# A change to a kernel

A Trainium2 kernel in raw Bass. Each change is traced through the code before it is run; then its result is given, and at the end why.

## The inputs

From the reference program:

~~~python
kernel_name = 'mk_vit_tower_postln_d1_tok_img256_r4_67c5bc'
~~~

The reference program's inputs, by name, type and shape:

~~~text
x: float32 [64, 64, 64, 64]
L0_tok_ln_q_w: float32 [64]
L0_tok_ln_q_b: float32 [64]
L0_tok_Wq: float32 [64, 64]
L0_tok_ln_kv_w: float32 [64]
L0_tok_ln_kv_b: float32 [64]
L0_tok_Wkv: float32 [128, 64]
L0_tok_proj_w: float32 [64, 64]
L0_tok_proj_b: float32 [64]
L0_attn_a: float32 [64]
L0_attn_W_B: float32 [64, 64]
L0_attn_b_B: float32 [64]
L0_attn_W_C: float32 [64, 64]
L0_attn_b_C: float32 [64]
L0_attn_W_D: float32 [64, 64]
L0_attn_b_D: float32 [64]
L0_ffn_sW1: float32 [64, 64]
L0_ffn_sb1: float32 [64]
L0_ffn_sW2: float32 [64, 128]
L0_ffn_sb2: float32 [128]
L0_ffn_sW3: float32 [128, 64]
L0_ffn_sb3: float32 [64]
L0_ffn_eW1: float32 [4, 64, 128]
L0_ffn_eb1: float32 [4, 128]
L0_ffn_eW2: float32 [4, 128, 64]
L0_ffn_eb2: float32 [4, 64]
L0_ffn_eW3: float32 [4, 64, 64]
L0_ffn_eb3: float32 [4, 64]
L0_ffn_gW: float32 [64, 4]
L0_ffn_gb: float32 [4]
~~~

## The kernel

This version passes the check below. Parts that the changes do not touch are left out, as marked.

~~~python
from contextlib import ExitStack
import numpy as np
import concourse.bass as bass
from concourse import mybir
ALU = mybir.AluOpType
ACT = mybir.ActivationFunctionType
AX = mybir.AxisListType
F32 = mybir.dt.float32
F32R = mybir.dt.float32r
P = 128
B, C, H, W = 64, 64, 64, 64
S = 4
# ... lines 13 to 15 left out
HW = (H // S) * (W // S)
PAIRS = B // 2
# ... lines 18 to 20 left out
CH = 512
NJ = PX // CH
E = 4
# ... lines 24 to 28 left out
ITERS = PAIRS // 2
G = 2 * HW // P
K_ONES, K_CEN, K_EYE, K_IND, K_AVG, K_PATCH, K_UP, K_EPS, K_SEL, K_END = 0, 128, 256, 384, 448, 512, 576, 592, 593, 1105
# ... lines 32 to 35 left out
W1 = R_GW - R_EW1
# ... lines 37 to 43 left out
N_PIECE = HP // CH
STORE = 4 * 16
N_RES = 4
def shape_constants():
    k = np.zeros((P, K_END), np.float32)
    blocks = np.kron(np.eye(2), np.ones((C, C))) / C
    k[:, K_ONES:K_CEN] = blocks
    k[:, K_CEN:K_EYE] = np.eye(P) - blocks
    k[:, K_EYE:K_IND] = np.eye(P)
# ... lines 53 to 57 left out
    for p in range(P):
        for b in range(2):
            k[p, K_PATCH + 32 * b + 16 * b + (p % W) // S] = 1.0
    for e in range(E):
        for f in range(E):
            k[:, K_UP + E * e + f] = float(f >= e)
    k[:, K_EPS] = EPS
    for m in range(2):
        for q in range(2):
            for h in range(2):
                for at in (0, LOW):
                    cols = K_SEL + (2 * q + m) * P + C * h
                    k[at + E * m + 2 * q + h, cols:cols + C] = 1.0
    return k
def build(nc, t):
    ctx = ExitStack()
    with ctx:
        def sb(name, *shape):
            return ctx.enter_context(nc.sbuf_tensor("sb_" + name, list(shape), F32))
        def sem(name):
            return ctx.enter_context(nc.semaphore(name))
        banks = [ctx.enter_context(nc.psum_tensor(f"bank{i}", [P, CH], F32)) for i in range(8)]
        arena = sb("arena", P, NF * 2 * PX)
        hT = sb("hT", P, PAIRS * HW)
        const = sb("const", P, K_END)
        xsq = sb("xsq", P, 2, PX)
        prodk = sb("prodk", P, 2, PX)
        sum16 = sb("sum16", P, 2 * PT)
        means = sb("means", P, NF, 2, 2 * PT)
        qbuf = sb("qbuf", P, 2, 2, PT, S)
        qstat = sb("qstat", P, 2 * PT)
        qrstd = sb("qrstd", P, 2 * PT)
        qraw = sb("qraw", P, 2 * PT)
        vstat = sb("vstat", P, CH)
        rstd = sb("rstd", P, CH)
        score = sb("score", P, CH)
        wgt = sb("wgt", P, CH)
        smx = sb("smx", P, 32)
        smxs = sb("smxs", P, 32 * S)
# ... lines 97 to 103 stand in the diff
        scaled = prodk[:, 0, 0:3 * P]
        wqkv = sb("wqkv", P, 3, P)
        bqkv = sb("bqkv", P, 4)
        indbk = sb("indbk", P, 64)
        rest_w = sb("rest_w", P, R_END)
        sv = sb("sv", P, N_SV)
        cz = sb("cz", P, L + 1, 2)
# ... lines 111 to 122 stand in the diff
        vecs = tok_w[:, T_VEC:T_END]
        wssm = rest_w[:, R_SSM:R_EW1].rearrange("p (a n) -> p a n", a=3)
        w1 = rest_w[:, R_EW1:R_GW]
        gw = rest_w[:, R_GW:R_SW3]
        sw3 = rest_w[:, R_SW3:R_EW2]
        ew2 = rest_w[:, R_EW2:R_EW3].rearrange("p (e n) -> p e n", e=E)
        ew3 = rest_w[:, R_EW3:R_GB].rearrange("p (q n) -> p q n", q=2)
        gbias = rest_w[:, R_GB:R_EB]
        ebias = rest_w[:, R_EB:R_END]
        def vec(n):
            return vecs[:, n:n + 1]
        ones64 = const[:, K_ONES:K_CEN]
        centre = const[:, K_CEN:K_EYE]
        eye = const[:, K_EYE:K_IND]
        eps = const[:, K_EPS:K_EPS + 1]
        one = const[:, K_UP + E - 1:K_UP + E]
        def ind(b):
            return const[:, K_IND + 32 * b:K_IND + 32 * b + 32]
        def patch(b):
            return const[:, K_PATCH + 32 * b:K_PATCH + 32 * b + 32]
        def avg(b):
            return const[:, K_AVG + 32 * b:K_AVG + 32 * b + 32]
        x = arena[:, :].rearrange("p (m b n) -> p m b n", m=NF, b=2)
        const_in = sem("const_in")
        tok_in = sem("tok_in")
        rest_in = sem("rest_in")
        coefs = sem("coefs")
        x_in = [sem(f"x_in{m}") for m in range(NF)]
        weights_scaled = sem("weights_scaled")
        setup_mm = sem("setup_mm")
        weights_centred = sem("weights_centred")
        biases_ready = sem("biases_ready")
        row_pairs_added = sem("row_pairs_added")
        rows_added = sem("rows_added")
        half_rows_added = sem("half_rows_added")
        patch_summed = sem("patch_summed")
        mean_taken = sem("mean_taken")
        q_moments_mm = sem("q_moments_mm")
# ... lines 161 to 205 left out
        chunk_fixed = [sem(f"chunk_fixed{h}") for h in range(2)]
        mixed_mm = sem("mixed_mm")
        gelu_ready = sem("gelu_ready")
        silu_ready = sem("silu_ready")
        residual_ready = sem("residual_ready")
        centred_mm = sem("centred_mm")
        centred_squared = sem("centred_squared")
        norm_variance_mm = sem("norm_variance_mm")
        norm_log_ready = sem("norm_log_ready")
        norm_rstd_ready = sem("norm_rstd_ready")
        normed_ready = sem("normed_ready")
        logits_mm = sem("logits_mm")
        logits_copied = sem("logits_copied")
        logits_turned = sem("logits_turned")
        logits_biased = sem("logits_biased")
        logits_max = sem("logits_max")
        logits_shifted = sem("logits_shifted")
        logits_exp = sem("logits_exp")
        logits_sum = sem("logits_sum")
        logits_inverse = sem("logits_inverse")
        gates_ready = sem("gates_ready")
        gates_compared = sem("gates_compared")
        ties_found = sem("ties_found")
        ties_counted = sem("ties_counted")
        wins_ready = sem("wins_ready")
        rank_ready = sem("rank_ready")
        gate_max = sem("gate_max")
        gates_shifted = sem("gates_shifted")
        gates_exp = sem("gates_exp")
        picked = sem("picked")
        picked_sum = sem("picked_sum")
        picked_inverse = sem("picked_inverse")
        routing_ready = sem("routing_ready")
        routing_turned = sem("routing_turned")
        ring_mm = sem("ring_mm")
        taken = [sem(f"taken{r}") for r in range(5)]
        weights_rounded = sem("weights_rounded")
        weights_split = sem("weights_split")
# ... lines 244 to 249 stand in the diff
        route_cleared = sem("route_cleared")
        out_rows_mm = sem("out_rows_mm")
        out_squared = sem("out_squared")
        out_square_sum = sem("out_square_sum")
        out_log_ready = sem("out_log_ready")
        out_rstd_ready = sem("out_rstd_ready")
        out_ready = sem("out_ready")
        stored = [sem(f"stored{i}") for i in range(2)]
        def count(value):
            return max(value, 0) if isinstance(value, int) else value
        def pipeline(eng, step, total):
            lead, tail = NF, NF
            for n in range(lead):
                step(n, n % NF)
            with eng.Fori(1, (total - tail) // NF) as k:
                for m in range(NF):
                    step(k * NF + m, m)
            for n in range(total - tail, total):
                step(n, n % NF)
        ring = banks[0:3]
        bank_s, bank_sq, bank_mu, bank_ag, bank_t = banks[3:8]
        drive_banks = (bank_sq, bank_mu)
        RING_K, RING_P, RING_V = 1, 9, 10
        mix = arena[:, :]
        pos = [0]
        def cut(n):
            a = mix[:, pos[0]:pos[0] + n]
            pos[0] += n
            return a
        h2 = cut(2 * CH).rearrange("p (i n) -> p i n", i=2)
        sq3 = cut(CH)
        ln3 = cut(CH)
        h1s = cut(CH)
        h1e = cut(8 * CH).rearrange("p (m e n) -> p m e n", m=2, e=E)
        h2s = cut(2 * CH).rearrange("p (m n) -> p m n", m=2)
        h2e = cut(4 * CH).rearrange("p (m q n) -> p m q n", m=2, q=2)
        h2w = cut(4 * CH).rearrange("p (m q n) -> p m q n", m=2, q=2)
        ysum = cut(CH)
        ysq = cut(CH)
        out_t = cut(2 * CH).rearrange("p (i a n) -> p i a n", i=2, a=2)
# ... lines 290 to 303 left out
        vel = xsq[:, 0, 0:CH]
        zin = xsq[:, 0, 2 * CH:3 * CH]
        vin = xsq[:, 0, 3 * CH:4 * CH]
        ctmp = xsq[:, 1, 0:2 * PAIRS]
        def chunk(a, n):
            return a.rearrange("p (n k) -> p n k", k=CH)[:, n, :]
        def at(h, j):
            return slice(h * HP + j * HS, h * HP + (j + 1) * HS)
        def piece(h, n, size=CH):
            return slice(h * HP + n * size, h * HP + (n + 1) * size)
        def tokens_at(h, n, steps):
            return hT[:, h * HP:(h + 1) * HP].rearrange("p (n j) -> p j n", j=L)[:, n * steps:(n + 1) * steps]
        def tokens_of(g):
            return slice((g // 2) * HW + g % 2, (g // 2 + 1) * HW, 2)
        bank_cen, bank_var, bank_base = banks[3], banks[4], banks[5]
        mix_ring = banks[0:3] + banks[6:8]
        RING = len(mix_ring)
        K_SHARED, K_SPREAD, K_SUM, USES = 13, 15, 19, 20
        def relu(eng, i, k):
# ... lines 323 to 332 left out
            bank, done = mix_ring[k % RING], taken[k % RING]
            if k % RING == 2:
                eng.tensor_scalar(dst, bank[:, :], bias, 0.0, ALU.add, ALU.max).then_inc(done, 1)
            else:
                eng.activation(dst, bank[:, :], ACT.Relu, bias=bias).then_inc(done, 1)
        def patch_sums(eng, u, m):
            eng.wait_ge(x_in[m], (u - m) * 8 + 32)
            rows = x[:, m, :, :].rearrange("p b (h s n) -> p (b h) s n", s=S, n=W)
            out = [rows2[:, i, :].rearrange("p (h n) -> p h n", n=W) for i in range(2)]
            eng.wait_ge(patch_summed, u)
            for i in range(2):
                eng.tensor_tensor(out[i], rows[:, :, 2 * i], rows[:, :, 2 * i + 1], ALU.add).then_inc(row_pairs_added, 1)
# ... lines 345 to 353 left out
        def low(eng, i, p, m):
            eng.wait_ge(high_ready, 2 * i + m + 1)
            rows, other = slice(C * m, C * m + C), slice(C - C * m, P - C * m)
            eng.tensor_tensor(parts[other, m, :], h2[rows, p], parts[rows, m, :].bitcast(F32),
                              ALU.subtract).then_inc(low_ready, 1)
# ... lines 359 to 362 left out
        def mixture(eng, step):
            for i in range(2):
                step(i, i)
            with eng.Fori(1, ITERS // 2 - 1) as k:
                for p in range(2):
                    step(2 * k + p, p)
            for i in range(ITERS - 2, ITERS):
# ... lines 370 to 372 left out
        block = ctx.enter_context(nc.Block())
        @block.sync
        def _(sp):
            def load(u, m):
                sp.wait_ge(values_mm, count((u - NF) * 8 + 8))
# ... lines 378 to 383 left out
            sp.dma_start(const[:, :], t["const"]).then_inc(const_in, 16)
# ... lines 385 to 391 left out
                sp.wait_ge(out_ready, i + 1)
                for a in range(2):
                    for m in range(2):
                        sp.dma_start(t["out"][2 * i + a, m].rearrange("(k f) c -> k f c", f=2),
                                     out_t[:, p, a].rearrange("p (f m c) -> p f m c", f=2, m=2)[:, :, m]
                                     ).then_inc(stored[p], 16)
            with sp.Fori(0, ITERS // 2) as k:
                for p in range(2):
                    store(2 * k + p, p)
            for p in range(2):
                sp.wait_ge(stored[p], STORE * (ITERS // 2))
        @block.gpsimd
        def _(pool):
            def softmax(u):
                sc = score[:, :].rearrange("p (h s n) -> p h s n", h=2, s=S)
                wg = wgt[:, :].rearrange("p (h s n) -> p h s n", h=2, s=S)
                def spread(a):
                    return a[:, :].rearrange("p (h n) -> p h n", h=2)[:, :, None, :].to_broadcast([P, 2, S, W])
                pool.wait_ge(scores_scaled, u + 1)
                pool.wait_ge(bias_term_ready, u + 1)
                pool.tensor_tensor(sc, sc, spread(cbias), ALU.add).then_inc(scores_biased, 1)
                pool.wait_ge(score_max_spread, u + 1)
                pool.tensor_tensor(sc, sc, spread(smxs), ALU.subtract).then_inc(scores_shifted, 1)
                pool.wait_ge(scores_exp, u + 1)
                pool.wait_ge(weights_turned, u)
                pool.tensor_tensor(wgt[:, :], score[:, :], rstd[:, :], ALU.mult).then_inc(weights_raw, 1)
                pool.wait_ge(weights_raw, u + 1)
                pool.wait_ge(inverse_sum_ready, u + 1)
                pool.tensor_tensor(wg, wg, spread(srz), ALU.mult).then_inc(weights_ready, 1)
            patch_sums(pool, 1, 1)
            softmax(0)
            def step(n, m):
                if not isinstance(n, int) or n + 2 < UNITS:
                    patch_sums(pool, n + 2, (m + 2) % NF)
                if not isinstance(n, int) or n + 1 < UNITS:
                    softmax(n + 1)
            pipeline(pool, step, UNITS)
            pool.wait_ge(rest_in, 16)
# ... lines 430 to 437 stand in the diff
                pool.wait_ge(ring_mm, count(USES * i - USES + K_SPREAD))
                for m in range(2):
                    rows = slice(C * m, C * m + C)
                    pool.tensor_tensor(parts_s[rows, m, :], h1s[rows], one[rows].to_broadcast([C, CH]),
                                       ALU.mult).then_inc(shared_high, 1)
                for m in range(2):
                    rows, other = slice(C * m, C * m + C), slice(C - C * m, P - C * m)
# ... lines 445 to 456 stand in the diff
            act.preload_act_table_set("natural_log_exp_and_others")
            def take_means(u, m):
                act.wait_ge(patch_summed, u + 1)
                act.activation(means[:, m, 0, :], sum16[:, :], ACT.Copy, scale=1.0 / N_PIX).then_inc(mean_taken, 1)
                act.activation(means[:, m, 1, :], sum16[:, :], ACT.Square, scale=1.0 / N_PIX).then_inc(mean_taken, 1)
            def q_rstd(u):
                act.wait_ge(q_moments_mm, u + 1)
                act.wait_ge(q_log_ready, u)
                act.activation(qstat[:, :], bank_sq[:, 0:2 * PT], ACT.Square).then_inc(q_mean_squared, 1)
                act.wait_ge(q_variance_ready, u + 1)
                act.activation(qstat[:, :], qstat[:, :], ACT.Ln, bias=eps).then_inc(q_log_ready, 1)
                act.wait_ge(q_log_ready, u + 1)
                act.wait_ge(q_scaled, u)
                act.activation(qrstd[:, :], qstat[:, :], ACT.Exp, scale=-0.5).then_inc(q_rstd_ready, 1)
            def query(u, m):
                act.wait_ge(q_scaled, u + 1)
                act.wait_ge(bias_term_mm, count(u - 1))
                act.wait_ge(keys_times_q, count(8 * u - 8))
                act.activation(qbuf[:, m % 2].rearrange("p b n t -> p (b n) t"),
                               qraw[:, :, None].to_broadcast([P, 2 * PT, S]), ACT.Identity,
                               scale=float(C) ** -0.5, bias=bqkv[:, 0:1]).then_inc(q_ready, 1)
            def squares(u, m, b):
                if b == 0:
                    act.wait_ge(x_in[m], (u - m) * 8 + 32)
                    act.wait_ge(pixel_square_mm, u)
                act.activation(xsq[:, b, :], x[:, m, b, :], ACT.Square).then_inc(pixels_squared, 1)
            def pixel_mean(u):
                act.wait_ge(pixel_mean_mm, u + 1)
                act.wait_ge(rstd_ready, u)
                act.activation(vstat[:, :], bank_mu[:, :], ACT.Square).then_inc(mean_squared, 1)
            def score_bias(u):
                act.wait_ge(bias_term_mm, u + 1)
                act.wait_ge(scores_biased, u)
                act.activation(cbias[:, :].rearrange("p (n t) -> p n t", t=S),
                               ring[0][:, 0:32][:, :, None].to_broadcast([P, 32, S]), ACT.Copy).then_inc(bias_term_ready, 1)
            def pixel_rstd(u):
                act.wait_ge(variance_ready, u + 1)
                act.activation(vstat[:, :], vstat[:, :], ACT.Ln, bias=eps).then_inc(log_ready, 1)
# ... lines 495 to 500 left out
            def copy_w(u, m):
                act.wait_ge(weights_turned, u + 1)
                act.wait_ge(values_weighted, count(8 * u - 8))
                act.activation(wT[:, m % 2, :], bank_t[:, :], ACT.Copy).then_inc(weights_copied, 1)
# ... lines 505 to 532 left out
                act.wait_ge(coefs, N_COEFS)
                for n in pieces:
                    act.wait_ge(drive_mm, N_PIECE * h + n + 1)
                    act.activation(force[:, piece(h, n)], drive_banks[n % 2][:, :], ACT.Identity,
                                   scale=sv[:, SV_F:SV_F + 1], bias=sv[:, SV_FB:SV_FB + 1]).then_inc(force_ready, 1)
            def step(n, m):
                nxt = not isinstance(n, int) or n + 1 < UNITS
                nxt2 = not isinstance(n, int) or n + 2 < UNITS
                prev = not isinstance(n, int) or n >= 1
                if nxt:
                    score_bias(n + 1)
                if prev:
                    copy_agg(n - 1)
                    if not nxt:
                        forcing(0, (0, 1))
                    copy_turned(n - 1)
                    if not nxt:
                        forcing(0, (2, 3))
                if nxt:
                    pixel_rstd(n + 1)
                if nxt2:
                    squares(n + 2, (m + 2) % NF, 0)
                copy_w(n, m)
                if nxt2:
                    squares(n + 2, (m + 2) % NF, 1)
                    take_means(n + 2, (m + 2) % NF)
                    q_rstd(n + 2)
                    query(n + 2, m)
                if nxt:
                    expo(n + 1)
                if nxt2:
                    pixel_mean(n + 2)
            pipeline(act, step, UNITS)
            forcing(0, (4, 5))
            copy_agg(UNITS - 1)
            forcing(0, (6,))
            copy_turned(UNITS - 1)
            forcing(0, (7,))
            forcing(1)
            def norm_sq(i):
                act.wait_ge(centred_mm, i + 1)
                act.wait_ge(norm_variance_mm, i)
                act.activation(sq3, bank_cen[:, :], ACT.Square).then_inc(centred_squared, 1)
            act.wait_ge(carry_step[0], 4 * NCK - 2)
            for j in range(L):
                act.activation(v_share[:, at(0, j)], vin[:, 0:HS], ACT.Copy, scale=cz[:, j + 1, 1:2]).then_inc(v_share_ready, 1)
            for h in range(2):
                act.preload_act_table(ACT.Gelu)
                for n in range(N_PIECE):
                    act.wait_ge(mixed_mm, N_PIECE * h + n + 1)
                    act.activation(force[:, piece(h, n)], banks[n][:, :], ACT.Gelu,
                                   bias=sv[:, SV_CD:SV_CD + 1]).then_inc(gelu_ready, 1)
                act.preload_act_table(ACT.Silu)
                act.wait_ge(gelu_ready, N_PIECE * (h + 1))
                for n in range(N_RES):
                    if h == 1 and n == N_RES - 2:
                        norm_sq(0)
                    a = force[:, piece(h, n, HP // N_RES)]
                    act.activation(a, a, ACT.Silu).then_inc(silu_ready, 1)
            act.preload_act_table_set("natural_log_exp_and_others")
            def norm_rstd(i):
                act.wait_ge(norm_variance_mm, i + 1)
                act.wait_ge(normed_ready, i)
                act.activation(ln3, bank_var[:, :], ACT.Ln, bias=eps).then_inc(norm_log_ready, 1)
                act.wait_ge(norm_log_ready, i + 1)
                act.activation(ln3, ln3, ACT.Exp, scale=-0.5).then_inc(norm_rstd_ready, 1)
            def high(i, p):
                act.wait_ge(normed_ready, i + 1)
                for m in range(2):
                    rows = slice(C * m, C * m + C)
                    act.activation(parts[rows, m, :], h2[rows, p], ACT.Copy).then_inc(high_ready, 1)
            def out_sq(i):
                act.wait_ge(out_rows_mm, i + 1)
                act.wait_ge(out_square_sum, i)
                act.activation(ysq, bank_base[:, :], ACT.Square).then_inc(out_squared, 1)
            def out_rstd(i):
                act.wait_ge(out_square_sum, i + 1)
                act.activation(y8[:, 2, :], y8[:, 2, :], ACT.Ln, scale=1.0 / C, bias=eps).then_inc(out_log_ready, 1)
                act.wait_ge(out_log_ready, i + 1)
                act.wait_ge(out_ready, i)
                act.activation(y8[:, 3, :], y8[:, 2, :], ACT.Exp, scale=-0.5).then_inc(out_rstd_ready, 1)
            norm_rstd(0)
            high(0, 0)
            def mstep(i, p):
                nxt = not isinstance(i, int) or i + 1 < ITERS
                prev = not isinstance(i, int) or i >= 1
                act.wait_ge(logits_mm, i + 1)
                act.wait_ge(logits_turned, i)
                act.activation(lg_rows, bank_var[:, 0:P], ACT.Copy).then_inc(logits_copied, 1)
# ... lines 622 to 642 left out
                act.activation(in_order(route[0:2 * E, :]), by_group(bank_var[0:2 * E, :]), ACT.Copy).then_inc(routing_high, 1)
                relu(act, i, 13)
                relu(act, i, 14)
                if nxt:
                    high(i + 1, (p + 1) % 2)
            mixture(act, mstep)
            out_sq(ITERS - 1)
            out_rstd(ITERS - 1)
        @block.tensor
        def _(pe):
            pe.wait_ge(const_in, 16)
            pe.wait_ge(weights_scaled, 3)
            pe.matmul(banks[0][:, 0:3 * P], centre, scaled[:, :],
# ... lines 656 to 662 left out
            def query(u, m):
# ... lines 664 to 666 left out
                pe.matmul(bank_sq[:, :], ones64, means[:, m].rearrange("p a n -> p (a n)"),
# ... lines 668 to 670 left out
            def head_sums(bank, what, b, src):
                for j in range(NJ):
                    mm = pe.matmul(bank[32 * j:32 * j + 32, :], what, src[:, j * CH:(j + 1) * CH],
# ... lines 674 to 687 left out
            def ring_free(u, idx):
                first = isinstance(u, int) and u <= 1
                last = isinstance(u, int) and u == UNITS - 1
                if idx <= 2:
                    if first:
                        pe.wait_ge(keys_times_q, 8 * u)
                    else:
                        pe.wait_ge(values_weighted, count(8 * (u - 2) + 6 + idx))
                elif idx == 3:
                    pe.wait_ge(bias_term_ready, u + 1)
                elif idx < RING_P:
                    pe.wait_ge(keys_times_q, count(8 * u + idx - 3))
                elif idx == RING_P:
                    if isinstance(u, int) and u >= UNITS - 2:
# ... lines 702 to 704 left out
                elif idx < RING_V + 2:
                    if last:
                        pe.wait_ge(values_weighted, 8 * u)
                    else:
                        pe.wait_ge(keys_times_q, count(8 * (u + 1) + idx - 3))
                elif idx == RING_V + 2:
                    pe.wait_ge(tokens_ready, u)
                else:
                    pe.wait_ge(values_weighted, count(8 * u + idx - RING_V - 2))
# ... lines 714 to 721 left out
            def keys(u, m, c):
                ring_free(u, RING_K + c)
                b, j = c // NJ, c % NJ
                pe.matmul(ring[(RING_K + c) % 3][:, :], wqkv[:, 1, :], x[:, m, b, j * CH:(j + 1) * CH],
# ... lines 726 to 737 left out
            def values(u, m, c):
                ring_free(u, RING_V + c)
                b, j = c // NJ, c % NJ
                for r in range(4):
                    at = j * CH + r * P
# ... lines 743 to 745 left out
            def aggregate(u, b):
# ... lines 747 to 749 left out
                for r in range(2):
                    for j in range(NJ):
                        rows = prodv[:, NJ * b + j, :].rearrange("p (h r k) -> p r h k", h=2, r=2)
                        mm = pe.matmul(bank_ag[32 * j:32 * j + 32, 0:2 * PT], patch(b), rows[:, r],
# ... lines 754 to 768 left out
            def drive(h, pieces=range(N_PIECE)):
                for n in pieces:
                    pe.wait_ge(force_ready, count(N_PIECE * h + n - 1))
# ... lines 772 to 785 left out
            def step(n, m):
                prev = not isinstance(n, int) or n >= 1
                nxt = not isinstance(n, int) or n + 1 < UNITS
                nxt2 = not isinstance(n, int) or n + 2 < UNITS
# ... lines 790 to 794 left out
                elif isinstance(n, int):
# ... lines 796 to 820 left out
                        scores(n + 1, 1)
                    if c == 1 and nxt2:
                        query(n + 2, m2)
                    if c == 5 and nxt2:
                        pixel_means(n + 2, m2)
                    if c == 5:
                        if not nxt:
                            drive(0, (4,))
                        aggregate(n, 0)
                if nxt2:
                    pixel_squares(n + 2, m2)
                if not nxt:
                    drive(0, (5,))
                aggregate(n, 1)
            pipeline(pe, step, UNITS)
            drive(0, (6,))
            turn_aggregate(UNITS - 1)
            drive(0, (7,))
            project(UNITS - 1)
            pe.wait_ge(tokens_ready, UNITS)
            drive(1)
            def direct(h, n):
                if h == 0:
                    pe.wait_ge(force_ready, 2 * N_PIECE)
                else:
                    pe.wait_ge(gelu_ready, n + 1)
                pe.matmul(banks[n][:, :], wssm[:, 2, :], tokens_at(h, n, 2), start=True, stop=False)
            for n in range(N_PIECE):
                direct(0, n)
            for h in range(2):
                for n in range(N_PIECE):
                    if h == 0:
                        pe.wait_ge(v_share_ready, 2 * n + 2)
                        pe.matmul(banks[n][:, :], wssm[:, 1, :], v_share[:, piece(0, n)], start=False, stop=False)
                    pe.wait_ge(chunk_fixed[h], fixed(h, 2 * n + 1))
                    pe.matmul(banks[n][:, :], wssm[:, 1, :], z[:, piece(h, n)],
                              start=False, stop=True).then_inc(mixed_mm, 1)
                if h == 0:
                    for n in range(N_PIECE):
# ... lines 860 to 872 stand in the diff
                pe.wait_ge(normed_ready, i + 1)
                pe.wait_ge(norm_log_ready, i + 1)
                pe.wait_ge(routing_low, i)
                for g in range(G):
                    mm = pe.matmul(bank_var[32 * g:32 * g + 32, 0:P], gw[:, :], h2[:, p, tokens_of(g)],
                                   start=True, stop=True)
                mm.then_inc(logits_mm, 1)
            def turn_logits(i):
                pe.wait_ge(logits_copied, i + 1)
                pe.transpose(bank_var[:, P:2 * P], lg_rows, eye).then_inc(logits_turned, 1)
            def ring_use(i, k):
                pe.wait_ge(taken[k % RING], USES // RING * i + k // RING)
                return mix_ring[k % RING]
            def out_rows(i):
                pe.wait_ge(taken[K_SUM % RING], USES // RING * i + K_SUM // RING + 1)
                pe.wait_ge(out_ready, i)
                for g in range(G):
                    mm = pe.matmul(bank_base[:, g * P:(g + 1) * P], ysum[:, tokens_of(g)], centre, start=True, stop=True)
                mm.then_inc(out_rows_mm, 1)
            def turn_routing(i, nxt):
                pe.wait_ge(routing_ready, i + 1)
                if nxt:
                    pe.wait_ge(norm_log_ready, i + 2)
                for g in range(G):
                    mm = pe.transpose(bank_var[0:2 * E, g * P:(g + 1) * P], wmoe[:, 2 * E * g:2 * E * (g + 1)], eye)
                mm.then_inc(routing_turned, 1)
            def mstep(i, p):
                nxt = not isinstance(i, int) or i + 1 < ITERS
                prev = not isinstance(i, int) or i >= 1
                pe.wait_ge(high_ready, 2 * i + 2)
                pe.wait_ge(low_ready, 2 * i + 2)
                bank = ring_use(i, 0)
                for m in range(2):
                    at = W1_S + C - C * m
                    for w, rows, start, stop in split(slice(at, at + P), parts[:, m, :]):
                        mm = pe.matmul(bank[:, :], w, rows, start=start and m == 0, stop=stop and m == 1)
                mm.then_inc(ring_mm, 1)
                turn_logits(i)
                for k in range(1, 9):
                    m, e = (k - 1) // E, (k - 1) % E
                    bank = ring_use(i, k)
                    for w, rows, start, stop in split(slice(e * P, e * P + P), parts[:, m, :]):
                        mm = pe.matmul(bank[:, :], w, rows, start=start, stop=stop)
# ... lines 916 to 932 left out
                for m in range(2):
                    bank = ring_use(i, K_SHARED + m)
                    for w, rows, start, stop in split(slice(W1_S2, W1_S2 + P), parts_s[:, m, :]):
                        mm = pe.matmul(bank[:, :], w, rows, start=start, stop=stop)
                    mm.then_inc(ring_mm, 1)
                if not isinstance(i, int) or i + 2 < ITERS:
                    centre_rows(i + 2)
                pe.wait_ge(routing_low, i + 1)
                for n in range(4):
                    pe.matmul(ring_use(i, K_SPREAD + n)[:, :], w1_high[0:N_ROUTE, W1 + n * P:W1 + (n + 1) * P],
# ... lines 943 to 949 left out
                for w in (w1_high, w1_low):
# ... lines 951 to 961 left out
            pe.wait_ge(residual_ready, N_RES)
# ... lines 963 to 970 left out
            out_rows(ITERS - 1)
        @block.vector
        def _(dve):
# ... lines 974 to 979 left out
            for n, v in ((0, V_LNQW), (1, V_LNKW), (2, V_LNKW)):
                dve.tensor_scalar(scaled[:, n * P:(n + 1) * P], raw[:, n * P:(n + 1) * P], vec(v), None,
                                  ALU.mult).then_inc(weights_scaled, 1)
            def svc(n):
                return sv[:, n:n + 1]
            link(dve.tensor_scalar(svc(SV_A), vec(V_A), DT * DT, None, ALU.mult))
            link(dve.tensor_scalar(svc(SV_S), svc(SV_A), 1.0, None, ALU.add))
            link(dve.reciprocal(svc(SV_S), svc(SV_S)))
            link(dve.scalar_tensor_tensor(svc(SV_NM), svc(SV_A), -1.0, svc(SV_S), ALU.mult, ALU.mult))
            link(dve.tensor_scalar(svc(SV_F), svc(SV_S), DT * DT, None, ALU.mult))
            link(dve.tensor_tensor(svc(SV_FB), svc(SV_F), vec(V_BB), ALU.mult))
            link(dve.tensor_tensor(svc(SV_CD), vec(V_BC), vec(V_BD), ALU.add))
            link(dve.tensor_scalar(svc(SV_NS), svc(SV_S), -1.0, None, ALU.mult))
# ... lines 993 to 996 left out
            def free_steps(first, last):
                for j in range(first, last):
                    link(dve.tensor_scalar(cacc[:, :], cz[:, j, :], svc(SV_NM), None, ALU.mult))
                    link(dve.scalar_tensor_tensor(cv[:, j + 1, :], cv[:, j, :], svc(SV_S), cacc[:, :], ALU.mult, ALU.add))
# ... lines 1001 to 1005 left out
            dve.tensor_scalar(bqkv[:, 0:1], banks[1][:, 0:1], float(C) ** -0.5, None, ALU.mult).then_inc(biases_ready, 1)
            dve.wait_ge(biases_ready, 2)
            dve.wait_ge(const_in, 16)
            dve.tensor_scalar(indbk[:, :], const[:, K_IND:K_AVG], bqkv[:, 1:2], None, ALU.mult).then_inc(weights_scaled, 1)
            dve.wait_ge(setup_mm, 3)
            dve.tensor_tensor(bqkv[:, 3:4], banks[2][:, 0:1], vec(V_PROJB), ALU.add).then_inc(weights_scaled, 1)
            def query_var(u):
                dve.wait_ge(q_mean_squared, u + 1)
                dve.tensor_tensor(qstat[:, :], bank_sq[:, 2 * PT:4 * PT], qstat[:, :], ALU.subtract).then_inc(q_variance_ready, 1)
            def query_scaled(u):
# ... lines 1016 to 1018 left out
                dve.tensor_tensor(qraw[:, :], bank_mu[:, 0:2 * PT], qrstd[:, :], ALU.mult).then_inc(q_scaled, 1)
            def pixel_var(u):
                dve.wait_ge(mean_squared, u + 1)
                dve.wait_ge(pixel_square_mm, u + 1)
                dve.tensor_tensor(vstat[:, :], bank_sq[:, :], vstat[:, :], ALU.subtract).then_inc(variance_ready, 1)
            def key_products(u, m, c):
# ... lines 1025 to 1028 left out
                if j == 0:
                    dve.wait_ge(scores_mm, count(2 * u - 1 + b))
                shape = "p (h s n) -> p h s n"
                q = qbuf[:, m % 2, b, 32 * j:32 * j + 32, :].rearrange("p (h w) t -> p h (w t)", h=2)
                dve.tensor_tensor(prodk[:, b, j * CH:(j + 1) * CH].rearrange(shape, h=2, s=S),
                                  ring[(RING_K + c) % 3][:, :].rearrange(shape, h=2, s=S),
                                  q[:, :, None, :].to_broadcast([P, 2, S, W]),
                                  ALU.mult).then_inc(keys_times_q, 1)
            def score_scale(u):
# ... lines 1038 to 1040 left out
                dve.tensor_tensor(score[:, :], bank_s[:, :], rstd[:, :], ALU.mult).then_inc(scores_scaled, 1)
            def by_patch(a):
                return a[:, :].rearrange("p (h s w t) -> p h w s t", h=2, s=S, w=16)
            def score_max(u):
# ... lines 1045 to 1048 left out
                dve.tensor_copy(smxs[:, :].rearrange("p (n t) -> p n t", t=S),
                                smx[:, :, None].to_broadcast([P, 32, S])).then_inc(score_max_spread, 1)
# ... lines 1051 to 1054 left out
            def score_inverse(u):
# ... lines 1056 to 1059 left out
                dve.tensor_copy(srz[:, :].rearrange("p (n t) -> p n t", t=S),
                                smx[:, :, None].to_broadcast([P, 32, S])).then_inc(inverse_sum_ready, 1)
            def value_products(u, m, c):
# ... lines 1063 to 1066 left out
                if j == 0:
                    dve.wait_ge(aggregate_mm, count(2 * u - 1 + b))
                k = wT[:, m % 2, :].rearrange("p (r k) -> p r k", r=4)[:, :, 32 * j + 16 * b:32 * j + 16 * b + 16]
                shape = "p (r k d) -> p r k d"
                dve.tensor_tensor(prodv[:, c, :].rearrange(shape, r=4, d=D),
                                  ring[(RING_V + c) % 3][:, :].rearrange(shape, r=4, d=D),
                                  k[:, :, :, None].to_broadcast([P, 4, 16, D]), ALU.mult).then_inc(values_weighted, 1)
            def tokens(u, m):
                dve.wait_ge(projected_mm, u + 1)
                half = m % 2
                pairs = hT[:, :].rearrange("p (g b n) -> p g b n", b=2, n=HW)
# ... lines 1078 to 1084 left out
            def scan_ahead(h, j):
                dve.wait_ge(scan_step[h], 2 * j - 1)
                if j + 1 < L:
                    dve.wait_ge(force_ready, N_PIECE * h + (j + 1) // 2 + 1)
                    dve.scalar_tensor_tensor(force[:, at(h, j + 1)], z[:, at(h, j - 1)], sv[:, SV_NS:SV_NS + 1],
                                             force[:, at(h, j + 1)], ALU.mult, ALU.add).then_inc(scan_step[h], 1)
            def scan_on(h, j):
                dve.wait_ge(scan_step[h], 2 * j - 1)
                dve.scalar_tensor_tensor(z[:, at(h, j)], z[:, at(h, j - 1)], sv[:, SV_G:SV_G + 1], force[:, at(h, j)],
                                         ALU.mult, ALU.add).then_inc(scan_step[h], 1)
# ... lines 1095 to 1098 left out
            def scan_last(h):
                dve.wait_ge(scan_step[h], 2 * L - 2)
                dve.tensor_tensor(seqs(vel, h), z[:, at(h, L - 1)], z[:, at(h, L - 2)],
                                  ALU.subtract).then_inc(scan_step[h], 1)
# ... lines 1103 to 1106 left out
            def carry_from(h, c):
                dve.wait_ge(scan_step[h], 2 * L - 1)
                dve.wait_ge(carry_step[h], 4 * c + 2)
                for o, (coef, loc) in enumerate(((cz, z[:, at(h, L - 1)]), (cv, seqs(vel, h)))):
                    dve.scalar_tensor_tensor(tmp(h, o), start(seqs(zin, h), c), coef[:, L, 0:1], start(loc, c),
                                             ALU.mult, ALU.add).then_inc(carry_step[h], 1)
            def carry_to(h, c):
                for o, (coef, dst) in enumerate(((cz, zin), (cv, vin))):
                    dve.wait_ge(carry_step[h], 4 * c + 4)
                    dve.scalar_tensor_tensor(start(seqs(dst, h), c + 1), start(seqs(vin, h), c), coef[:, L, 1:2], tmp(h, o),
                                             ALU.mult, ALU.add).then_inc(carry_step[h], 1)
# ... lines 1118 to 1132 left out
            def step(n, m):
                nxt = not isinstance(n, int) or n + 1 < UNITS
                nxt2 = not isinstance(n, int) or n + 2 < UNITS
# ... lines 1136 to 1146 left out
                if not isinstance(n, int) or n >= 1:
# ... lines 1148 to 1167 left out
            def fix_z(h, j):
                dve.wait_ge(carry_step[h], 4 * NCK - 2)
                dve.scalar_tensor_tensor(z[:, at(h, j)], seqs(zin, h), cz[:, j + 1, 0:1], z[:, at(h, j)],
                                         ALU.mult, ALU.add).then_inc(chunk_fixed[h], 1)
            def fix_v(h, j):
                dve.wait_ge(chunk_fixed[h], max(2 * j, 1))
                dve.scalar_tensor_tensor(z[:, at(h, j)], seqs(vin, h), cz[:, j + 1, 1:2], z[:, at(h, j)],
                                         ALU.mult, ALU.add).then_inc(chunk_fixed[h], 1)
            def residual(h):
                for n in range(N_RES):
                    dve.wait_ge(silu_ready, N_RES * h + n + 1)
                    dst = tokens_at(h, n, L // N_RES)
                    out = force[:, piece(h, n, HP // N_RES)].rearrange("p (j n) -> p j n", n=HS)
                    dve.scalar_tensor_tensor(dst, dst, 2.0, out, ALU.mult, ALU.add).then_inc(residual_ready, 1)
# ... lines 1182 to 1205 left out
            def normed(i, p):
                dve.wait_ge(norm_rstd_ready, i + 1)
                dve.wait_ge(low_ready, count(2 * i - 2))
                dve.wait_ge(taken[K_SUM % RING], count(USES // RING * (i - 1)))
                dve.tensor_tensor(h2[:, p, :], bank_cen[:, :], ln3, ALU.mult).then_inc(normed_ready, 1)
            def by_row(a):
                return a.rearrange("p (n e) -> p n e", e=E)
            def spread(a):
                return a[:, :, None].to_broadcast([P, 8, E])
            def routing(i):
                mx = l8[:, 0, :]
                dve.wait_ge(logits_turned, i + 1)
                turned = bank_var[:, P:2 * P].rearrange("p (g t m e) -> p g t m e", g=G, t=4, m=2)[:, :, 0]
                dve.tensor_tensor(lg.rearrange("p (g m e) -> p g m e", g=G, m=2), turned,
                                  gbias[:, None, None, :].to_broadcast([P, G, 2, E]), ALU.add).then_inc(logits_biased, 1)
# ... lines 1221 to 1223 left out
                dve.tensor_tensor(by_row(lgx), by_row(lg), spread(mx), ALU.subtract).then_inc(logits_shifted, 1)
            def gates(i):
# ... lines 1226 to 1231 left out
                dve.tensor_tensor(by_row(gat), by_row(lgx), spread(rc), ALU.mult).then_inc(gates_ready, 1)
# ... lines 1233 to 1235 left out
                dve.tensor_tensor(by_row(pick), by_row(gat), spread(m1), ALU.subtract).then_inc(gates_shifted, 1)
                own = by_row(gat)[:, :, :, None].to_broadcast([P, 8, E, E])
                other = by_row(gat)[:, :, None, :].to_broadcast([P, 8, E, E])
                square = "p (n e f) -> p n e f"
                up = const[:, K_UP:K_EPS].rearrange("p (e f) -> p e f", f=E)[:, None, :, :].to_broadcast([P, 8, E, E])
# ... lines 1241 to 1244 left out
                dve.tensor_tensor(ti, ti, up, ALU.mult).then_inc(ties_counted, 1)
                dve.wait_ge(ties_counted, i + 1)
                dve.tensor_tensor(beat, beat, tie, ALU.subtract).then_inc(wins_ready, 1)
                dve.wait_ge(wins_ready, i + 1)
                dve.tensor_reduce(by_row(lg), bt, AX.X, ALU.add).then_inc(rank_ready, 1)
            def chosen(i):
# ... lines 1251 to 1253 left out
                dve.scalar_tensor_tensor(pick, lg, 1.5, pick, ALU.is_lt, ALU.mult).then_inc(picked, 1)
# ... lines 1255 to 1259 left out
                dve.tensor_tensor(by_row(wmoe), by_row(pick), spread(inv), ALU.mult).then_inc(routing_ready, 1)
            def route_low(i):
                dve.wait_ge(routing_high, i + 1)
                high = route[0:2 * E, :].bitcast(F32)
                dve.tensor_tensor(in_order(route[LOW:LOW + 2 * E, :]), by_group(bank_var[0:2 * E, :]), in_order(high),
                                  ALU.subtract).then_inc(routing_low, 1)
            def weigh(i, n):
# ... lines 1267 to 1271 left out
                dve.tensor_tensor(h2w[:, m, q], mix_ring[k % RING][:, :], h2e[:, m, q],
                                  ALU.mult).then_inc(taken[k % RING], 1)
# ... lines 1274 to 1278 left out
            def rows(a):
                return a.rearrange("p (n c) -> p n c", c=C)
            def square_sum(i):
                dve.wait_ge(out_squared, i + 1)
                dve.wait_ge(out_rstd_ready, i)
                dve.tensor_reduce(y8[:, 2, :], rows(ysq), AX.X, ALU.add).then_inc(out_square_sum, 1)
            def finish(i, p):
                dve.wait_ge(out_rstd_ready, i + 1)
                dve.wait_ge(stored[p], count((i - p) * (STORE // 2)))
                dve.tensor_tensor(out_t[:, p].rearrange("p a (n c) -> p (a n) c", c=C), rows(bank_base[:, :]),
                                  y8[:, 3, :][:, :, None].to_broadcast([P, 8, C]),
                                  ALU.mult).then_inc(out_ready, 1)
            normed(0, 0)
            low(dve, 0, 0, 0)
            def mstep(i, p):
                prev = not isinstance(i, int) or i >= 1
# ... lines 1295 to 1301 left out
                if not isinstance(i, int) or i + 1 < ITERS:
# ... lines 1303 to 1311 left out
            square_sum(ITERS - 1)
            finish(ITERS - 1, (ITERS - 1) % 2)
# ... lines 1314 to 1344 left out
        for at in (0, LOW):
# ... lines 1346 to 1353 left out
def kernel(**inputs):
# ... lines 1355 to 1357 left out
    arrays = {
# ... lines 1359 to 1361 left out
        "const": shape_constants(),
# ... lines 1363 to 1369 left out
~~~

## The check

Each version is built for the chip and then run in the instruction-level simulator with its race detector on. The run must end, and the outputs must be finite and agree with the reference within bounds. A version can fail by a data race, a semaphore race, a deadlock, NaN or inf, wrong values, a read of memory that it has not written, or a refusal by the build. The simulator fills memory that was never written with NaN and refuses most reads of bytes that still belong to an earlier tile. The race detector takes semaphore waits and drains, with what follows from them, as order. Queue order serves between TensorE's matmuls and transposes, except in the row-tile case below; on another engine it does not order a compute instruction's write after an earlier compute instruction's read, whatever the distance. It also counts as data races, when nothing orders them, two engines on one PSUM bank and 32-partition quadrant, reads included; two matmuls from different row tiles of one tiling mode into one bank and quadrant; and two Pool instructions in which different Q7 cores both read or both write the same 16 partitions, the cores being counted from each operand's start partition. A wait on an engine's compute instruction covers its earlier compute instructions. Most reads of SBUF or PSUM bytes last written under another tensor's name are refused, padding included.

## Change 1, to the kernel above

~~~diff
--- before.py
+++ after.py
@@ -97,7 +97,6 @@
         ssm = sb("ssm", P, 32)
         srz = sb("srz", P, 32 * S)
         cbias = sb("cbias", P, 32 * S)
-        wT = sb("wT", P, 2, CH)
         aggr_t = sb("aggr_t", P, 2 * PT)
         aggr = sb("aggr", P, 2 * PT)
         tok_w = sb("tok_w", P, T_END)
@@ -111,12 +110,15 @@
         cv = sb("cv", P, L + 1, 2)
         cacc = sb("cacc", P, 2)
         with (nc.sbuf_tensor("sb_prodv", [P, 8, CH], F32) as prodv,
+              nc.sbuf_tensor("sb_wT", [P, 2, CH], F32) as wT,
               nc.sbuf_tensor("sb_rows2", [P, 2, 1024], F32) as rows2):
             pass
-        w1_high = ctx.enter_context(nc.sbuf_tensor("sb_w1_high", [P, W1 + 4 * P], F32R))
+        w1_high = ctx.enter_context(nc.sbuf_tensor("sb_w1_high", [P, W1 + 6 * P], F32R))
         w1_low = ctx.enter_context(nc.sbuf_tensor("sb_w1_low", [P, W1], F32R))
         parts = ctx.enter_context(nc.sbuf_tensor("sb_parts", [P, 2, CH], F32R))
         route = ctx.enter_context(nc.sbuf_tensor("sb_route", [P, CH], F32R))
+        parts_t = ctx.enter_context(nc.sbuf_tensor("sb_parts_t", [P, 2, CH], F32R))
+        parts_q = ctx.enter_context(nc.sbuf_tensor("sb_parts_q", [P, 2, CH], F32R))
         parts_s = ctx.enter_context(nc.sbuf_tensor("sb_parts_s", [P, 2, CH], F32R))
         raw = tok_w[:, T_RAW:T_PROJ]
         projw = tok_w[:, T_PROJ:T_VEC]
@@ -244,6 +246,10 @@
         high_ready = sem("high_ready")
         low_ready = sem("low_ready")
         shared_high = sem("shared_high")
+        tokens_high = sem("tokens_high")
+        tokens_split = sem("tokens_split")
+        squares_high = sem("squares_high")
+        squares_split = sem("squares_split")
         shared_split = sem("shared_split")
         routing_high = sem("routing_high")
         routing_low = sem("routing_low")
@@ -430,8 +436,9 @@
             pool.wait_ge(aggregate_mm, 2 * UNITS)
             pool.tensor_copy(w1_high[:, 0:W1], w1).then_inc(weights_rounded, 1)
             pool.tensor_copy(w1_high[:, W1:W1 + 4 * P], const[:, K_SEL:K_END]).then_inc(weights_rounded, 1)
+            pool.tensor_copy(w1_high[:, W1 + 4 * P:W1 + 6 * P], const[:, K_ONES:K_EYE]).then_inc(weights_rounded, 1)
             pool.memset(route[:, :].bitcast(F32), 0.0).then_inc(route_cleared, 1)
-            pool.wait_ge(weights_rounded, 2)
+            pool.wait_ge(weights_rounded, 3)
             pool.tensor_tensor(w1_low[:, :], w1, w1_high[:, 0:W1].bitcast(F32), ALU.subtract).then_inc(weights_split, 1)
             def split_shared(i):
                 pool.wait_ge(taken[0], USES // RING * i + 1)
@@ -445,12 +452,28 @@
                     pool.wait_ge(shared_high, 2 * i + m + 1)
                     pool.tensor_tensor(parts_s[other, m, :], h1s[rows], parts_s[rows, m, :].bitcast(F32),
                                        ALU.subtract).then_inc(shared_split, 1)
+            def split_whole(n, parts, rows, high, done):
+                pool.tensor_tensor(parts[:, 0, :], rows, one.to_broadcast([P, CH]), ALU.mult).then_inc(high, 1)
+                pool.wait_ge(high, n + 1)
+                pool.tensor_tensor(parts[:, 1, :], rows, parts[:, 0, :].bitcast(F32), ALU.subtract).then_inc(done, 1)
+            def split_tokens(i):
+                pool.wait_ge(centred_mm, i)
+                split_whole(i - 2, parts_t, chunk(hT[:, :], i), tokens_high, tokens_split)
+            def split_squares(i):
+                pool.wait_ge(centred_squared, i + 1)
+                pool.wait_ge(norm_variance_mm, i)
+                split_whole(i - 1, parts_q, sq3, squares_high, squares_split)
             def mstep(i, p):
+                if not isinstance(i, int) or i + 1 < ITERS:
+                    split_squares(i + 1)
                 split_shared(i)
+                if not isinstance(i, int) or i + 2 < ITERS:
+                    split_tokens(i + 2)
                 if not isinstance(i, int) or i + 1 < ITERS:
                     for m in range(2):
                         low(pool, i + 1, (p + 1) % 2, m)
             low(pool, 0, 0, 1)
+            pool.wait_ge(residual_ready, 2 * N_RES)
             mixture(pool, mstep)
         @block.scalar
         def _(act):
@@ -860,13 +883,23 @@
                         direct(1, n)
             def centre_rows(i):
                 pe.wait_ge(normed_ready, i)
-                if isinstance(i, int) and i == 2:
-                    pe.wait_ge(residual_ready, 2 * N_RES)
-                pe.matmul(bank_cen[:, :], centre, chunk(hT[:, :], i), start=True, stop=True).then_inc(centred_mm, 1)
+                if isinstance(i, int) and i < 2:
+                    pe.matmul(bank_cen[:, :], centre, chunk(hT[:, :], i), start=True, stop=True).then_inc(centred_mm, 1)
+                else:
+                    pe.wait_ge(tokens_split, i - 1)
+                    by = w1_high[:, W1 + 5 * P:W1 + 6 * P]
+                    pe.matmul(bank_cen[:, :], by, parts_t[:, 0, :], start=True, stop=False)
+                    pe.matmul(bank_cen[:, :], by, parts_t[:, 1, :], start=False, stop=True).then_inc(centred_mm, 1)
             def variance(i):
-                pe.wait_ge(centred_squared, i + 1)
                 pe.wait_ge(logits_biased, i)
-                pe.matmul(bank_var[:, :], ones64, sq3, start=True, stop=True).then_inc(norm_variance_mm, 1)
+                if isinstance(i, int) and i < 1:
+                    pe.wait_ge(centred_squared, i + 1)
+                    pe.matmul(bank_var[:, :], ones64, sq3, start=True, stop=True).then_inc(norm_variance_mm, 1)
+                else:
+                    pe.wait_ge(squares_split, i)
+                    by = w1_high[:, W1 + 4 * P:W1 + 5 * P]
+                    pe.matmul(bank_var[:, :], by, parts_q[:, 0, :], start=True, stop=False)
+                    pe.matmul(bank_var[:, :], by, parts_q[:, 1, :], start=False, stop=True).then_inc(norm_variance_mm, 1)
             def split(w, rows):
                 return (w1_high[:, w], rows, True, False), (w1_low[:, w], rows, False, True)
             def logits(i, p):
~~~

### Trace

1. The diff, hunk by hunk.
- Hunk 1: `wT` leaves the long-lived `sb` list.
- Hunk 2: `wT` [P, 2, CH] joins the released scope between `prodv` and `rows2`. `w1_high` grows by 2*P columns. `parts_t` and `parts_q` (F32R, [P, 2, CH]) are allocated before `parts_s`.
- Hunk 3: new semaphores `tokens_high`, `tokens_split`, `squares_high`, `squares_split`.
- Hunk 4: a third Pool copy, `const[:, K_ONES:K_EYE]` into `w1_high[:, W1+4P:W1+6P]`. The `weights_rounded` wait goes from 2 to 3.
- Hunk 5: Pool gains `split_whole`, `split_tokens`, `split_squares`, and a wait `residual_ready >= 2*N_RES` before `mixture`.
- Hunk 6: `centre_rows(i>=2)` and `variance(i>=1)` become two F32R matmuls each into `bank_cen` and `bank_var`. The PE wait on `residual_ready` is removed.

2. Space. Removing `wT` frees 4096 bytes per partition below the scope. The released scope was 16384 + 8192 = 24576 bytes and is now 28672, so its top stays where it was. The tensors after it grow by 1024 + 4096 + 4096 = 9216 and start 4096 lower, a net rise of 5120 bytes if they set the peak. NF, PX, R_END and T_END are left out, so the total cannot be formed.

3. Aliasing with `wT`. The F32R tensors can take the bytes of `prodv`, `wT` and `rows2`. Can Pool overwrite `wT` while it is in use?
- The last writer is `copy_w` on ACT, and the readers are the `value_products` on DVE.
- Pool's first write follows `pool.wait_ge(aggregate_mm, 2 * UNITS)`.
- `aggregate` reads `prodv[:, NJ*b+j]`, which `value_products` writes from `wT`. Its wait lines are left out, but that data dependency places the last `aggregate_mm` increment after the last `value_products`, and so after the last read and write of `wT`.
- After that point only the new names are written and read. `parts_t[:, 0]` and `parts_t[:, 1]` are written in full over 128 partitions before PE reads them, and `parts_q` likewise.

4. New weight columns. `K_ONES:K_EYE` is 0:256, holding `ones64` at 0:128 and `centre` at 128:256.
- So `W1+4P:W1+5P` is `ones64`, used by `variance`, and `W1+5P:W1+6P` is `centre`, used by `centre_rows`. The pairing is right.
- The values are 1/64, -1/64, 63/64 and 0, all of six significant bits or fewer, so no low weight part is needed.
- Pool waits for `weights_rounded >= 3`, then later increments `squares_split` and `tokens_split`. PE waits on those before it first reads `by`, which orders the copy before the read.
- Any PE wait on `weights_rounded` in the left-out lines 963 to 970 is not visible. A value of 2 would still denote the first two copies, since all three increments come from Pool in order.

5. Counts of `split_tokens`. ITERS = 32 // 2 = 16. Pool `mstep(i)` calls `split_tokens(i+2)` for i = 0..13: i = 0, 1 are ints, `Fori(1, 7)` gives i = 2..13, and i = 14, 15 skip it.
- Token 2: n = 0, waits `tokens_high >= 1`, leaves `tokens_split` = 1. `centre_rows(2)` waits for 2-1 = 1.
- Token 9: n = 7, waits for 8, leaves 8. PE waits for 8.
- Token 15: n = 13, waits for 14, leaves 14. PE waits for 14.
- In the dynamic loop `i+2 >= 4`, so the else branch is the right one. Counts and waits agree on every trip.

6. Write-after-read on `parts_t`. `split_tokens(i)` waits `centred_mm >= i`, which means `centre_rows(0..i-1)` are complete. The increment sits on the second matmul, and the Trainium skill's page "TensorE: Matmul & The Clock Gate" states that matmuls start and end in program order, so the first matmul is covered too. Pool's own earlier read of `parts[:, 0]` incremented `tokens_split`, PE waited for it, and `centred_mm` followed. That chain orders the new write after Pool's own read, which queue order alone would not. For i = 2 the buffer has no earlier user under this name.

7. Reads of `hT` by Pool. `residual` on DVE writes `hT` in 2*N_RES = 8 instructions. The removed PE wait at i == 2 is replaced by `pool.wait_ge(residual_ready, 2 * N_RES)` before every `split_tokens`. Half 0 holds 16 pairs of HW = 256 tokens, that is chunks 0..7. `centre_rows(0)` and `centre_rows(1)` therefore stay covered by `pe.wait_ge(residual_ready, N_RES)`.

8. `split_squares(i)`, i = 1..15, called from `mstep(0..14)`.
- i = 1: waits `centred_squared >= 2` and `norm_variance_mm >= 1`, n = 0, leaves `squares_split` = 1. `variance(1)` waits for 1.
- i = 15: waits for 16 and 15, n = 14, leaves 15. PE waits for 15.
- `norm_variance_mm >= i` closes the write-after-read on `parts_q`.
- `sq3` is now read by Pool. Can `norm_sq(i+1)` overwrite it early? It waits `norm_variance_mm >= i+1`. `variance(i)` increments that only after `squares_split >= i`, which is after both Pool reads of `sq3`.
- The dropped `centred_squared` wait reaches PE through Pool.

9. `bank_cen` reuse. `centre_rows(i)` keeps `pe.wait_ge(normed_ready, i)`. `normed(i-1)` follows `norm_rstd(i-1)`, `variance(i-1)` and `norm_sq(i-1)`, so both readers of the bank are done. For `bank_var`, `logits_biased >= i` is kept, and the new wait only delays the write. Each group has one `start=True` on a full bank.

10. Deadlock. Pool order in step i is `split_squares(i+1)`, `split_shared(i)`, `split_tokens(i+2)`, `low(i+1)`.
- `split_squares(i+1)` needs `centre_rows(i+1)`, issued in PE `mstep(i-1)`. That needs token split i+1 from Pool step i-1, which is earlier in Pool's queue.
- It also needs `variance(i)`, fed by Pool step i-1, and `norm_sq(i+1)` on ACT. The call sites of `norm_sq` and `variance` inside the steps are left out (lines 622 to 642 and 916 to 932).
- PE needs `shared_split` only near K_SHARED = 13, and `variance(i+1)` precedes `centre_rows(i+2)` by data, matching Pool's order.
- `split_tokens(i+2)` waits only for `centre_rows(i+1)`.
- The `residual_ready >= 8` wait stands after `low(pool, 0, 0, 1)`, and the printed `residual` depends on `silu_ready` alone.
- The printed lines show no cycle.

11. Pool legality and neighbours.
- All Pool operands are in SBUF. The F32R output with a broadcast `one` multiplies in SBUF only.
- The two instructions of `split_whole` start at partition 0 on every operand, so each core keeps its own 16 partitions, and the `high` wait separates them.
- Neighbours: `split_shared` reads `one[rows]` in its first pair, with operands starting at partition 64 for m = 1. Counted from the start partition, core 0 reads `one` at partitions 64..79. The preceding `split_squares(i+1)` first instruction read the same `one` bytes at 64..79 with core 4.
- Is that pair ordered? `pool.wait_ge(high, n + 1)` waits on that first instruction before anything later issues, which closes it.
- The reverse pair is `split_shared`'s `one[64:128]` read against `split_tokens`' read of `one`. `pool.wait_ge(shared_high, 2*i+m+1)` reaches 2i+2 at m = 1, which covers it.
- The second instruction of `split_whole` is not waited on by Pool. It touches `sq3`, `hT`, `parts_q` and `parts_t`, which `low` and `split_shared` do not touch. It stays with the same cores on the next trip.

12. Weighing. No fault follows from the printed lines. The riskiest new access is Pool's read of `one` by differing cores, closed by the `high` and `shared_high` waits. Next is the overwrite of `wT`'s bytes, closed by `aggregate_mm >= 2*UNITS`. The space total and the unseen call order remain open. The high-plus-low split keeps the accuracy. The forecast is a pass.

Verdict before the run: it passes the check (chance of passing: 70 in 100).

### Result

The version failed with a data race.

~~~text
RaceCondition: Serialization hazard (Pool instruction with Q7 core 4 reading SBUF partitions 64-79 then Pool instruction with Q7 core 0 reading SBUF partitions 64-79): the earlier instruction is Pool instruction #296 and engine Pool is only synchronized with Pool instructions through #295 when the current instruction issues; two Q7 cores both reading, or both writing, the same 16 SBUF partitions at the same time can corrupt data and hang the Pool engine (seen on trn2 hardware). Make the Pool engine wait for the earlier instruction's completion before it issues the current one.
Earlier instruction:
I-530 :  PL TensorTensor wait:S[squares_high]>=1 out=[dt.float32r@sb_parts_q_set+512:[[1024, 128], [1, 512]]] in=[dt.float32@sb_arena_set+1024:[[16384, 128], [1, 512]], dt.float32@sb_parts_q_set:[[1024, 128], [1, 512]]] op=AluOpType.subtract  update:S[squares_split]++1
Current instruction:
I-534 :  PL TensorTensor out=[dt.float32r@sb_parts_s_set+66048:[[1024, 64], [1, 512]]] in=[dt.float32@sb_arena_set+1050624:[[16384, 64], [1, 512]], dt.float32@sb_const_set+71299:[[1105, 64], [0, 512]]] op=AluOpType.mult  update:S[shared_high]++1
~~~

## Trying a fix

Pool #296, I-530, is `split_whole`'s subtract for `split_squares(1)`. It starts at partition 0, so core 4 reads partitions 64-79. I-534 is the m = 1 multiply of `split_shared(0)`. It starts at 64, so core 0 reads them. Different tensors do not excuse this. The `high` wait reaches only #295; the added subtract has no wait after it.

The same slip follows `split_tokens`: `low` at m = 0 writes 64-127. A wait on `done` ending `split_whole` mends both exits. Entries need order too. `split_shared(i)` ends with subtracts on the upper half before `split_tokens(i + 2)`, and `low(i)` precedes `split_squares(i + 1)`. Waits on `shared_split` and `low_ready` supply it, leaving the old half-width helpers alone.

~~~diff
--- before.py
+++ after.py
@@ -457,8 +457,11 @@
                 pool.wait_ge(high, n + 1)
                 pool.tensor_tensor(parts[:, 1, :], rows, parts[:, 0, :].bitcast(F32), ALU.subtract).then_inc(done, 1)
+                pool.wait_ge(done, n + 1)
             def split_tokens(i):
+                pool.wait_ge(shared_split, 2 * i - 2)
                 pool.wait_ge(centred_mm, i)
                 split_whole(i - 2, parts_t, chunk(hT[:, :], i), tokens_high, tokens_split)
             def split_squares(i):
+                pool.wait_ge(low_ready, 2 * i)
                 pool.wait_ge(centred_squared, i + 1)
                 pool.wait_ge(norm_variance_mm, i)
~~~

Every change between full-width and half-width Pool work now has a completion wait. `done` reaches n + 1; `shared_split` reaches 2 * i - 2 after `split_shared(i - 2)`; `low_ready` reaches 2 * i after `low(i - 1)`, with the DVE supplying one of the first two. Those increments precede the waits without needing later Pool work, and no space is added. A fault in the left-out engine order could still show, which is the main risk. Chance of passing: 84 in 100.

The patched version passed the check.

The run confirms that the patch cures the race, though the patched version was not run on a chip. It gives up overlap between the helper's last subtract and Pool's next work. The three waits were not tested singly; the failing run passed the first entry to `split_squares` without the `low_ready` wait. "Every change" is too wide: `w1_low`'s full-width subtract precedes `low(pool, 0, 0, 1)` with no Pool wait on `weights_split` between. Neither run reported that pair; its order would have to come through the `high_ready` wait in `low` and lines that are left out.

## Why change 1 failed

The check's description sets the rule: unordered Pool instructions race when different Q7 cores both read, or both write, the same 16 partitions; no shared bytes are needed. Before the change, the loop's neighbouring Pool operands all spanned 64 partitions from 0 or 64, so each partition kept one core. The message reports corruption and hangs on trn2. The Trainium skill's "GPSIMD Engine Reference" agrees that consecutive Pool instructions are no barrier.

The trace in hindsight. Step 11 went wrong: "The second instruction of `split_whole` is not waited on by Pool. It touches `sq3`, `hT`, `parts_q` and `parts_t`, which `low` and `split_shared` do not touch." It assumed that the hazard needs shared bytes. The step already had core 4 against core 0 at 64..79, but applied it only to `one` and the first instruction.

The same error leaves the closure around `split_tokens` incomplete: the `shared_high` wait does cover the multiplies, as the step says, but no printed Pool wait covers the subtracts. The patched version adds waits on both sides, which no run tested alone.

Step 12 was therefore wrong that no fault follows from the printed lines, and it named the wrong riskiest access. The counts in steps 2, 5 and 8 hold.

To carry over. When Pool instructions have operands that start at different partitions, as a 128-partition one from 0 and a half-width one from 64 do, map cores to partitions for reads and for writes, whatever tensors they name. Compare every pair that no wait orders, adjacent or not: here the m = 0 multiply stands between the two that raced. Where different cores both read, or both write, the same 16 partitions, find a wait, direct or through another engine, that puts the earlier one's completion before the later one, including after the last instruction of a new helper.
